# A change to a kernel

A Trainium2 kernel in raw Bass. Each change is traced through the code before it is run; then its result is given, and at the end why.

## The inputs

The reference program's inputs, by name, type and shape:

~~~text
x: float32 [3327, 128]
adj: float32 [3327, 3327]
L0_gnn_W: float32 [128, 128]
L0_gnn_b: float32 [128]
L1_gnn_cmt_weight: float32 [4096, 1]
L1_gnn_W: float32 [128, 128]
L1_gnn_a1: float32 [128, 1]
L1_gnn_a2: float32 [128, 1]
L2_gnn_node_weight: float32 [256, 128]
L2_gnn_node_bias: float32 [128]
L2_gnn_edge_weight: float32 [128, 128]
L2_gnn_edge_bias: float32 [128]
L3_gnn_gat_W: float32 [3, 128, 128]
L3_gnn_gat_a: float32 [3, 256, 1]
L3_gnn_edge_Wih: float32 [384, 128]
L3_gnn_edge_Whh: float32 [384, 128]
L3_gnn_edge_bih: float32 [384]
L3_gnn_edge_bhh: float32 [384]
L3_gnn_node_Wih: float32 [384, 128]
L3_gnn_node_Whh: float32 [384, 128]
L3_gnn_node_bih: float32 [384]
L3_gnn_node_bhh: float32 [384]
~~~

## The kernel

This version passes the check below. Parts that the changes do not touch are left out, as marked.

~~~python
from contextlib import ExitStack
import concourse.bass as bass
from concourse import mybir
from concourse.alu_op_type import AluOpType as ALU
ACT = mybir.ActivationFunctionType
AX = mybir.AxisListType
F32, BF16, F16, I8, I32 = (mybir.dt.float32, mybir.dt.bfloat16, mybir.dt.float16, mybir.dt.int8, mybir.dt.int32)
N, F = 3327, 128
P = 128
TILES = -(-N // P)
NP = TILES * P
GROUPS = TILES // 2
PAIRS = GROUPS // 2
GW = 2 * P
CHUNKS = GROUPS
CW = 2 * GW
HEADS = 3
ALPHA = 0.2
EPS = 1e-5
NO_EDGE = -127.0
CODE = 2.0 ** 46
PAD_SCORE = -1e38
MAX_WIDTH = 512
BLOCKS = [(o, min(MAX_WIDTH, NP - o)) for o in range(0, NP, MAX_WIDTH)]
G3 = 3 * F
VR = 6 * HEADS
def program(nc, d, out):
    ctx = ExitStack()
    with ctx:
        def sb(name, shape, dt=F32):
            return ctx.enter_context(nc.sbuf_tensor(name, shape, dt))
        def sem(name):
            return ctx.enter_context(nc.semaphore(name))
# ... lines 34 to 40 left out
        V = shared[0:VR, :]
        ring = sb("ring", [P, CHUNKS, CW])
        Pb = sb("Pb", [P, 2, 2, NP])
# ... lines 44 to 83 left out
        cols = sb("cols", [P, 16, TILES])
        rs, sd, D, dg, mn, nf1, zs, std, rstd, ndg, npos, fin, mean, var, diff, nneg = (cols[:, k, :] for k in range(16))
        m2 = sb("m2", [P, 2, 2])
        um = sb("um", [P, 2, 2])
        nm = sb("nm", [P, 2, 2])
        rz = sb("rz", [P, 2, 2])
        row = sb("row", [1, 4])
        flag = sb("flag", [1, 4], I32)
        ps = ctx.enter_context(nc.psum_tensor("ps", [P, 8, MAX_WIDTH], F32))
        def UA(par):
            return ps[:, par, 0:GW]
        def UP(par):
            return ps[:, 2 + par, 0:GW]
        def UN(par):
            return ps[:, 4 + par, 0:GW]
        def Z(par):
            return ps[:, 6 + par, 0:GW].rearrange("p (a f) -> p a f", a=2)
        def TB(k):
            return ps[:, 2 + k, :]
        def GT(par):
            return ps[:, 4 + 2 * par:6 + 2 * par, :]
        xT_kept = nc.dram_tensor("xT_kept", [P, NP], F32, kind="Internal").ap()
        ncodes = nc.dram_tensor("ncodes", [GROUPS, P, 2, NP], I8, kind="Internal").ap()
        codes = nc.dram_tensor("codes", [GROUPS, P, 2, NP], I8, kind="Internal").ap()
# ... lines 108 to 127 left out
        staged = sem("staged")
        hstaged = sem("hstaged")
        mask_done = sem("mask_done")
        u_done = sem("u_done")
        u_out = sem("u_out")
        z_done = sem("z_done")
        z_out = sem("z_out")
        y_done = sem("y_done")
        st_done = sem("st_done")
        mv_done = sem("mv_done")
        x_done = sem("x_done")
        turned = sem("turned")
        xT_done = sem("xT_done")
        cols_done = sem("cols_done")
        e_done = sem("e_done")
        e_out = sem("e_out")
        wk_in = sem("wk_in")
        s_done = sem("s_done")
        shifted = sem("shifted")
        leaky = sem("leaky")
        e_leaky = sem("e_leaky")
        p_done = sem("p_done")
        t_done = sem("t_done")
        q_done = sem("q_done")
        es_zero = sem("es_zero")
        mm_done = sem("mm_done")
        rz_done = sem("rz_done")
        pre_done = sem("pre_done")
        th_done = sem("th_done")
        gv = sem("gv")
        cand_done = sem("cand_done")
        n_done = sem("n_done")
        gru_done = sem("gru_done")
        un_out = sem("un_out")
        ncode_in = sem("ncode_in")
        ncoded = sem("ncoded")
        ncode_out = sem("ncode_out")
        spilled = sem("spilled")
        em_done = sem("em_done")
        em_out = sem("em_out")
        em_leaky = sem("em_leaky")
        nblock_in = [sem(f"nblock_in{b}") for b in range(4)]
        nstep = sem("nstep")
        xT_back = sem("xT_back")
        sync_passed = sem("sync_passed")
        vector_passed = sem("vector_passed")
        out_done = sem("out_done")
        block = ctx.enter_context(nc.Block())
        class Places:
            def __init__(self, order, buffers):
                self.order, self.buffers, self.lag = order, buffers, len(buffers) - 1
                assert len(order) == 2 * CHUNKS
            def at(self, par, c):
                return self.order[par * CHUNKS + c]
            def sbuf(self, par, c):
                return self.buffers[self.at(par, c)]
            def psum(self, par, c):
                return TB(self.at(par, c))
            def earlier(self, base, g, par, c):
                k = par * CHUNKS + c
                back = next(n for n in range(1, 2 * CHUNKS) if self.order[k - n] == self.order[k])
                if is_(g, 0) and back > c:
                    return base * CHUNKS
                return (base + g) * CHUNKS + c + 1 - back
        flat = lambda a: a[:].rearrange("p a n -> p (a n)")
        four_places = Places([0, 1, 2, 3] * 3 + [0, 1, 2] + [0, 1, 2, 3] * 2 + [0, 1, 2],
                             [qt[:, 0], qt[:, 1], flat(stage), flat(hstage)])
        two_places = Places([0, 1] * CHUNKS, [qt[:, 0], qt[:, 1]])
        nblock = hstage[:].rearrange("p a n -> p (a n)").bitcast(I8).rearrange("p (q w) -> p q w", q=4)
        class Cells:
            def __init__(self, space):
                cells = space[:, 4 * F:16 * F].rearrange("p (k a f) -> p k a f", k=6, a=2)
                self.pre = space[:, 0:4 * F].rearrange("p (a f) -> p a f", a=2)
                self.hn, self.inn, self.rh, self.cand, self.n, self.hm = (cells[:, k] for k in range(6))
        one_space = Cells(work)
        two_spaces = [Cells(ring[:, 4 * par:4 * par + 4].rearrange("p c w -> p (c w)")) for par in range(2)]
        USES = ((GROUPS + 1) // 2, GROUPS // 2)
        CONSTS = 4 + 4 * HEADS
        W_ALL = 16 * 19
        NB = len(BLOCKS)
        NSTEPS = 1 + 2 * NB
        def groups(eng, body):
            body(0, 0, 0)
            body(1, 1, 0)
            with eng.Fori(0, (GROUPS - 3) // 2) as i:
                body(i * 2 + 2, 0, i + 1)
                body(i * 2 + 3, 1, i + 1)
            body(GROUPS - 1, 0, GROUPS // 2)
        def is_(g, k):
            return isinstance(g, int) and g == k
        def either(eng, section):
            eng.wait_ge(flag_ready, 1)
            negative = eng.value_load(flag[0:1, 0:1], min_val=0, max_val=1)
            with eng.If(negative):
                section(True)
            with eng.Else():
                section(False)
        def passed(eng, s):
            eng.sem_inc(s, 1)
        def ge(eng, s, value):
            if not isinstance(value, int) or value > 0:
                eng.wait_ge(s, value)
        @block.sync
        def _(sp):
# ... lines 232 to 236 left out
            for e in range(2):
                k += [(gb[:, e, 0:3].rearrange("p a f -> p (a f)"), d["gbi"][e:e + 1].to_broadcast([P, G3])),
                      (stage[:, e], d["gbh"][e:e + 1, 0:2 * F].to_broadcast([P, 2 * F])),
                      (gb[:, e, 3], d["gbh"][e:e + 1, 2 * F:].to_broadcast([P, F]))]
            assert 16 * len(k) == W_ALL
            for dst, src in k:
                sp.dma_start(dst, src).then_inc(weights_in, 16)
            def nat_load(g, par):
                sp.dma_start(Pb[:, par], d["adj"][g]).then_inc(nat_in[par], 16)
            def nat(g, par, n):
                if not is_(g, 0) and not is_(g, GROUPS - 1):
                    sp.wait_ge(diag_done, g)
                    passed(sp, sync_passed)
                    sp.wait_ge(summed, g * 2)
                    passed(sp, sync_passed)
                    nat_load(g + 1, 1 - par)
                sp.wait_ge(coded, g + 1)
                passed(sp, sync_passed)
                sp.dma_start(codes[g], code[:, par]).then_inc(code_out[par], 16)
# ... lines 256 to 258 left out
            def ring_group(pas, g, free, before):
                for c in range(CHUNKS):
                    sp.wait_ge(free, before + c + 1)
                    if c == 0 or pas == 3:
                        passed(sp, sync_passed)
                    sp.dma_start(ring[:, c], d["adjT"][g, :, c]).then_inc(ring_in[c], 16)
            def ring_pass(pas):
                with sp.Fori(0, GROUPS) as g:
                    ring_group(pas, g, ring_free, (g + pas * GROUPS) * CHUNKS)
            def code_load(unit, g, par):
                ge(sp, s_done, (unit * GROUPS + g) * 2 if is_(g, 0) else (unit * GROUPS + g - 1) * 2)
                passed(sp, sync_passed)
                sp.dma_start(code[:, par], codes[g]).then_inc(code_in[par], 16)
# ... lines 272 to 288 left out
            def heads(negative):
                if negative:
                    sp.sem_inc(ncode_out, 16)
                    with sp.Fori(0, GROUPS) as g:
                        sp.wait_ge(ncoded, g * 2 + 2)
                        passed(sp, sync_passed)
                        sp.dma_start(Pb[:, 0], d["adj"][bass.ds(g, 1)].rearrange("o p a n -> (o p) a n")).then_inc(ncode_in, 16)
                        sp.wait_ge(ncoded, g * 2 + 4)
                        passed(sp, sync_passed)
# ... lines 298 to 301 left out
                with sp.Fori(0, HEADS) as k:
                    def head_group(g, par, n):
# ... lines 304 to 307 left out
                        if negative:
                            for tt in range(2):
                                for b, (o_, w) in enumerate(BLOCKS):
# ... lines 311 to 313 left out
                                    elif is_(g, 0) and tt == 0:
                                        sp.wait_ge(s_done, (k + 1) * TILES)
                                    else:
                                        sp.wait_ge(nstep, (t - 1) * NSTEPS + 2 * (b + NB - 4) + 3)
# ... lines 318 to 323 left out
                if negative:
                    sp.wait_ge(s_done, (HEADS + 1) * TILES)
                    sp.dma_start(xT[:], xT_kept).then_inc(spilled, 16)
                    sp.wait_ge(spilled, 32)
# ... lines 328 to 335 left out
        def _(pool):
            g_ = nc.gpsimd
            g_.memset(ones[:], 1.0).then_inc(consts, 1)
            pool.wait_ge(consts, 1)
            g_.affine_select(out=ident[:], in_=ones[:], compare_op=ALU.is_equal, fill=0.0, base=0,
                             pattern=[[-1, P]], channel_multiplier=1).then_inc(consts, 1)
            for k in range(2 * HEADS):
                g_.affine_select(out=sel[:, k], in_=ones[0:VR], compare_op=ALU.is_ge, fill=0.0, base=-3 * k,
                                 pattern=[[0, P]], channel_multiplier=1).then_inc(consts, 1)
            pool.wait_ge(consts, 2 + 2 * HEADS)
            for k in range(2 * HEADS):
                g_.affine_select(out=sel[:, k], in_=sel[:, k], compare_op=ALU.is_ge, fill=0.0, base=3 * k + 2,
                                 pattern=[[0, P]], channel_multiplier=-1).then_inc(consts, 1)
            g_.tensor_copy(identb[:], ident[:]).then_inc(consts, 1)
            g_.tensor_scalar(nident[:], ident[:], NO_EDGE, 0.0, ALU.mult, ALU.add).then_inc(consts, 1)
            pool.wait_ge(xs_done, TILES)
            def stage_x(g, par, n):
                if not is_(g, 0):
                    ge(pool, u_done, g - 1)
                g_.tensor_copy(stage[:, par].rearrange("p (a f) -> p a f", a=2),
                               xs[:, bass.ds(g * 2, 2)]).then_inc(staged, 1)
# ... lines 357 to 359 left out
            def stage_l3(g, par, n):
                if not is_(g, 0):
                    pool.wait_ge(z_done, 2 + 3 * GROUPS + g - 1)
                g_.tensor_copy(hstage[:, par], xT[:, bass.ds(g * GW, GW)])
                g_.tensor_tensor(stage[:, par].rearrange("p (a f) -> p a f", a=2), x[:, bass.ds(g * 2, 2)],
                                 ndg[:, bass.ds(g * 2, 2), None].to_broadcast([P, 2, F]), ALU.mult)
                g_.tensor_tensor(gstage[:, par], gs[:, bass.ds(g * 2, 2), 0:VR],
                                 npos[:, bass.ds(g * 2, 2), None].to_broadcast([P, 2, VR]), ALU.mult)
                op = g_.tensor_tensor(nstage[:, par], gs[:, bass.ds(g * 2, 2), VR // 2:],
                                      nneg[:, bass.ds(g * 2, 2), None].to_broadcast([P, 2, VR]), ALU.mult)
                op.then_inc(staged, 1)
# ... lines 371 to 380 left out
            def stage_gru(g, par, n):
                if not is_(g, 0):
                    pool.wait_ge(u_done, 7 * GROUPS + g - 1)
                g_.tensor_copy(stage[:, par].rearrange("p (a f) -> p a f", a=2),
                               es[:, bass.ds(g * 2, 2)]).then_inc(staged, 1)
                if not is_(g, 0):
                    pool.wait_ge(z_done, 2 + 7 * GROUPS + g - 1)
                g_.tensor_copy(hstage[:, par], xT[:, bass.ds(g * GW, GW)]).then_inc(hstaged, 1)
            groups(pool, stage_gru)
        @block.scalar
        def _(act):
            A_ = nc.scalar.activation
            def copy_u(seq, g, par, scale=1.0):
                act.wait_ge(u_done, seq * GROUPS + g + 1)
                act.wait_ge(z_done, seq * GROUPS + g + (2 if is_(g, 0) else 1))
                return A_(ub[:, par], UA(par), ACT.Copy, scale=scale)
            def roots(layer):
                act.wait_ge(mv_done, layer + 1)
                A_(std[:, :], var[:, :], ACT.Sqrt, bias=epsc[:], scale=1 / F).then_inc(root, 1)
            def turn_copies(first):
                for b, (o_, w) in enumerate(BLOCKS):
                    act.wait_ge(turned, first + b + 1)
                    A_(xT[:, o_:o_ + w], ps[:, b % 4, 0:w], ACT.Copy).then_inc(xT_done, 1)
            def score_copies(before):
                for b, (o_, w) in enumerate(BLOCKS):
                    act.wait_ge(e_done, before + b + 1)
                    A_(ebc[:, o_:o_ + w], ps[:, 4 + b % 2, 0:w], ACT.Copy, scale=1 / CODE).then_inc(e_out, 1)
            def sums(g, par, n):
                act.wait_ge(nat_in[par], (n + 1) * 16)
                for tt in range(2):
                    ge(act, summed, g * 2 + tt)
                    A_(ps[:].rearrange("p a b -> p (a b)")[:, 0:NP], Pb[:, par, tt], ACT.Copy,
                       accum_out=rs[:, bass.ds(g * 2 + tt, 1)]).then_inc(summed, 1)
            groups(act, sums)
            act.wait_ge(summed, TILES)
            act.wait_ge(consts, 1)
            A_(sd[:, :], rs[:, :], ACT.Sqrt, bias=ones[:, 0:1]).then_inc(root, 1)
            groups(act, lambda g, par, n: copy_u(0, g, par).then_inc(u_out, 1))
            roots(0)
            turn_copies(0)
            score_copies(0)
            act.wait_ge(small, F1_READY)
            def probs(g, par, n):
                for tt in range(2):
                    t = g * 2 + tt
                    act.wait_ge(s_done, t + 1)
                    f = nf1[:, bass.ds(t, 1)]
                    A_(um[:, par, tt:tt + 1], m2[:, par, tt:tt + 1], ACT.Identity, bias=f)
                    A_(Pb[:, par, tt], Pb[:, par, tt], ACT.Identity, bias=f).then_inc(shifted, 1)
                    act.wait_ge(leaky, t + 1)
                    A_(Pb[:, par, tt], Pb[:, par, tt], ACT.Exp, bias=nm[:, par, tt:tt + 1], scale=-1.0,
                       accum_out=zs[:, bass.ds(t, 1)]).then_inc(p_done, 1)
                if not is_(g, 0):
                    copy_u(1, g - 1, 1 - par).then_inc(u_out, 1)
            groups(act, probs)
            copy_u(1, GROUPS - 1, 0).then_inc(u_out, 1)
            roots(1)
            def copies2(g, par, n):
                copy_u(2, g, par)
                A_(upb[:, par], UP(par), ACT.Copy).then_inc(u_out, 1)
            groups(act, copies2)
            roots(2)
            turn_copies(NB)
            def gru_tanh(e, g, w):
                act.wait_ge(pre_done, e * GROUPS + g + 1)
                A_(w.pre, w.pre, ACT.Tanh, scale=0.5).then_inc(th_done, 1)
            def gru_cand(e, g, w):
                act.wait_ge(cand_done, e * GROUPS + g + 1)
                A_(w.n, w.cand, ACT.Tanh).then_inc(n_done, 1)
            def copies3(g, par, n):
                if not is_(g, 0):
                    gru_tanh(0, g - 1, one_space)
                    gru_cand(0, g - 1, one_space)
                copy_u(3, g, par)
                A_(V[:, bass.ds(g * GW, GW)], UP(par)[0:VR], ACT.Copy).then_inc(u_out, 1)
            groups(act, copies3)
            gru_tanh(0, GROUPS - 1, one_space)
            gru_cand(0, GROUPS - 1, one_space)
            with act.Fori(0, HEADS) as k:
                act.wait_ge(s_done, (k + 1) * TILES)
                score_copies((k + 1) * NB)
                def head_probs(g, par, n):
                    for tt in range(2):
                        act.wait_ge(s_done, (k + 1) * TILES + g * 2 + tt + 1)
                        A_(Pb[:, par, tt], Pb[:, par, tt], ACT.Exp, bias=m2[:, par, tt:tt + 1], scale=-1.0,
                           accum_out=zs[:, bass.ds(g * 2 + tt, 1)]).then_inc(p_done, 1)
                    if not is_(g, 0):
                        copy_u(k + 4, g - 1, 1 - par).then_inc(u_out, 1)
                groups(act, head_probs)
                copy_u(k + 4, GROUPS - 1, 0).then_inc(u_out, 1)
            def copies4(g, par, n):
                copy_u(7, g, par, scale=1.0 / HEADS).then_inc(u_out, 1)
                if not (is_(g, 0) or is_(g, 1)):
                    gru_cand(1, g - 2, two_spaces[par])
                if not is_(g, 0):
                    gru_tanh(1, g - 1, two_spaces[1 - par])
            groups(act, copies4)
            gru_cand(1, GROUPS - 2, two_spaces[1])
            gru_tanh(1, GROUPS - 1, two_spaces[0])
# ... lines 480 to 482 left out
        def _(pe):
# ... lines 484 to 493 left out
            def product(seq, g, par, mats):
                pe.wait_ge(u_out, seq * GROUPS + g + 1)
                pe.wait_ge(z_out, seq * GROUPS + g + (2 if is_(g, 0) else 1))
                for tt in range(2):
                    for k, (u, w) in enumerate(mats(par)):
                        last = mm(Z(par)[:, tt], lhsT=u[:, tt * P:(tt + 1) * P], rhs=w, start=(k == 0),
                                  stop=(k == len(mats(par)) - 1))
                last.then_inc(z_done, 1)
            def u_finished(count):
                pe.wait_ge(ring_free, (count + 1) * CHUNKS)
                pe.sem_inc(u_done, 1)
            def turn(first, before):
                for b, (o_, w) in enumerate(BLOCKS):
                    pe.wait_ge(x_done, first + (o_ + w) // P)
                    if b >= 4:
                        pe.wait_ge(xT_done, before + b - 3)
                    for q in range(w // P):
                        last = nc.tensor.transpose(ps[:, b % 4, q * P:(q + 1) * P], x[:, o_ // P + q], ident[:])
                    last.then_inc(turned, 1)
            def scores(weight, src, before, ready=None):
                for b, (o_, w) in enumerate(BLOCKS):
                    if ready is not None:
                        pe.wait_ge(xT_done, ready + b + 1)
                    ge(pe, e_out, before + b - 1)
                    mm(ps[:, 4 + b % 2, 0:w], lhsT=weight, rhs=src[:, o_:o_ + w], start=True,
                       stop=True).then_inc(e_done, 1)
            pe.wait_ge(xs_done, TILES)
            def dense0(g, par, n):
                for c in range(CHUNKS):
                    if c == CHUNKS - 1:
                        pe.wait_ge(staged, g + 1)
                        for tt in range(2):
                            mm(UA(par)[:, tt * P:(tt + 1) * P], lhsT=stage[:, par, tt * P:(tt + 1) * P], rhs=ident[:],
                               start=False, stop=False)
                    pe.wait_ge(ring_in[c], (g + 1) * 16)
                    for jj in range(2):
                        last = mm(UA(par), lhsT=xs[:, 2 * c + jj], rhs=ring[:, c, jj * GW:(jj + 1) * GW],
                                  start=(c == 0 and jj == 0), stop=(c == CHUNKS - 1 and jj == 1))
                    last.then_inc(ring_free, 1)
                    if c == 1 and not is_(g, 0):
                        product(0, g - 1, 1 - par, lambda q: [(ub[:, q], W0[:])])
                u_finished(g + 1)
            groups(pe, dense0)
            product(0, GROUPS - 1, 0, lambda q: [(ub[:, q], W0[:])])
            def attention(seq, unit, w, places):
                base = unit * GROUPS
                def turn_chunk(g, par, c):
                    k = (base + g) * CHUNKS + c
                    if c == 0:
                        pe.wait_ge(p_done, (base + g) * 2 + 2)
                    ge(pe, q_done, places.earlier(base, g, par, c))
                    for jj in range(2):
                        for tt in range(2):
                            last = nc.tensor.transpose(places.psum(par, c)[:, (2 * jj + tt) * P:(2 * jj + tt + 1) * P],
                                                       Pb[:, par, tt, (2 * c + jj) * P:(2 * c + jj + 1) * P], ident[:])
                    last.then_inc(t_done, 1)
                def use_chunk(g, par, c):
                    pe.wait_ge(q_done, (base + g) * CHUNKS + c + 1)
                    for jj in range(2):
                        last = mm(UA(par), lhsT=x[:, 2 * c + jj], rhs=places.sbuf(par, c)[:, jj * GW:(jj + 1) * GW],
                                  start=(c == 0 and jj == 0), stop=(c == CHUNKS - 1 and jj == 1))
                    last.then_inc(mm_done, 1)
                    if c == CHUNKS - 1:
                        pe.wait_ge(mm_done, (base + g + 1) * CHUNKS)
                        pe.sem_inc(u_done, 1)
                def body(g, par, n):
                    for c in range(CHUNKS):
                        turn_chunk(g, par, c)
                        if c >= places.lag:
                            use_chunk(g, par, c - places.lag)
                        elif not is_(g, 0):
                            use_chunk(g - 1, 1 - par, CHUNKS - places.lag + c)
                        if c == 5 and not is_(g, 0):
                            product(seq, g - 1, 1 - par, lambda q: [(ub[:, q], w)])
                groups(pe, body)
                for c in range(CHUNKS - places.lag, CHUNKS):
                    use_chunk(GROUPS - 1, 0, c)
                product(seq, GROUPS - 1, 0, lambda q: [(ub[:, q], w)])
            turn(0, 0)
            pe.wait_ge(small, WREP_READY)
            scores(wrep[:], xT, 0, ready=0)
            for t in range(TILES):
                last = mm(ps[:, 6, t:t + 1], lhsT=xT[:, t * P:(t + 1) * P], rhs=w12[:, 0:1], start=True, stop=True)
            last.then_inc(cols_done, 1)
            attention(1, 0, W1[:], four_places)
            pe.wait_ge(x_done, 2 * TILES)
            pe.wait_ge(small, X16_READY)
            def layer2(negative):
                sums = lambda q: ([(ub[:, q], W2[:, 0]), (upb[:, q], W2[:, 1])] +
                                  ([(unb[:, q], W2[:, 2])] if negative else []))
                def product2(g, par):
                    if negative:
                        pe.wait_ge(un_out, g + 1)
                    product(2, g, par, sums)
                def dense2(g, par, n):
                    for c in range(CHUNKS):
                        pe.wait_ge(ring_in[c], (g + 1 + GROUPS) * 16)
                        pe.wait_ge(mask_done, g * CHUNKS + c + 1)
                        for jj in range(2):
                            cut = slice(jj * GW, (jj + 1) * GW)
                            first, final = (c == 0 and jj == 0), (c == CHUNKS - 1 and jj == 1)
                            for to, m in ((UP(par), mask), (UN(par), nmask))[:1 + negative]:
                                for k in range(2):
                                    mm(to, lhsT=x16[:, 2 * c + jj, k], rhs=m[:, (c + par) % 2, cut],
                                       start=first and k == 0, stop=final and k == 1)
                            last = mm(UA(par), lhsT=x[:, 2 * c + jj], rhs=ring[:, c, cut], start=first, stop=final)
                        last.then_inc(ring_free, 1)
                        if c == 1 and not is_(g, 0):
                            product2(g - 1, 1 - par)
                    u_finished(GROUPS + g + 1)
# ... lines 604 to 614 left out
            def gate_products(seq, e, g, par):
                pe.wait_ge(u_out, seq * GROUPS + g + 1)
                pe.wait_ge(z_out, seq * GROUPS + g + (2 if is_(g, 0) else 1))
                for tt in range(2):
                    cut = slice(tt * P, (tt + 1) * P)
                    gt = GT(par)[:, tt]
                    mm(gt[:, G3:4 * F], lhsT=hstage[:, par, cut], rhs=gru[:, 2 * e + 1, 2 * F:], start=True, stop=True)
                    mm(gt[:, 2 * F:G3], lhsT=ub[:, par, cut], rhs=gru[:, 2 * e, 2 * F:], start=True, stop=True)
                    mm(gt[:, 0:2 * F], lhsT=ub[:, par, cut], rhs=gru[:, 2 * e, 0:2 * F], start=True, stop=False)
                    last = mm(gt[:, 0:2 * F], lhsT=hstage[:, par, cut], rhs=gru[:, 2 * e + 1, 0:2 * F], start=False,
                              stop=True)
                last.then_inc(z_done, 1)
            def layer3(negative):
                masked = ((mask, 0, gstage), (nmask, VR // 2, nstage))[:1 + negative]
                def dense3(g, par, n):
                    for c in range(CHUNKS):
# ... lines 631 to 639 left out
                        for jj in range(2):
                            cut = slice(jj * GW, (jj + 1) * GW)
                            first, final = (c == 0 and jj == 0), (c == CHUNKS - 1 and jj == 1)
                            for m, at, _ in masked:
                                mm(UP(par)[0:VR], lhsT=gs[:, 2 * c + jj, at:at + VR], rhs=m[:, (c + par) % 2, cut],
                                   start=first and at == 0, stop=final and m is masked[-1][0])
                            last = mm(UA(par), lhsT=x[:, 2 * c + jj], rhs=ring[:, c, cut], start=first, stop=final)
                        last.then_inc(ring_free, 1)
# ... lines 648 to 654 left out
            def heads(negative):
                with pe.Fori(0, HEADS) as k:
                    pe.wait_ge(wk_in, k + 1)
                    scores(selk[:, 0], V, (k + 1) * NB)
                    if negative:
                        pe.wait_ge(e_out, (k + 2) * NB)
                        for b, (o_, w) in enumerate(BLOCKS):
                            if b >= 2:
                                pe.wait_ge(em_out, k * NB + b - 1)
                            mm(ps[:, 4 + b % 2, 0:w], lhsT=selk[:, 1], rhs=V[:, o_:o_ + w], start=True,
                               stop=True).then_inc(em_done, 1)
                    attention(k + 4, k + 1, wk[:], two_places if negative else four_places)
            either(pe, heads)
            def node(g, par, n):
                pe.wait_ge(staged, 2 * GROUPS + g + 1)
                for tt in range(2):
                    cut = slice(tt * P, (tt + 1) * P)
                    last = nc.tensor.transpose(UA(par)[:, cut], stage[:, par, cut], ident[:])
                last.then_inc(u_done, 1)
                if not is_(g, 0):
                    pe.wait_ge(hstaged, g)
                    gate_products(7, 1, g - 1, 1 - par)
# ... lines 677 to 681 left out
        def _(ve):
            v = nc.vector
            steps = [0]
            def step(ins):
                ins.then_inc(small, 1)
                steps[0] += 1
                ve.wait_ge(small, steps[0])
# ... lines 689 to 700 left out
            def scan(g, par, n):
                ve.wait_ge(nat_in[par], (n + 1) * 16)
                ge(ve, diag_done, g)
                v.tensor_reduce(mn[:, bass.ds(g * 2, 2)], Pb[:, par], AX.X, ALU.min)
                ge(ve, code_out[par], n * 16)
                v.tensor_scalar(code[:, par], Pb[:, par], 0.0, NO_EDGE, ALU.is_le, ALU.mult).then_inc(coded, 1)
                for tt in range(2):
                    op = v.tensor_tensor(hb[:, tt], Pb[:, par, tt, bass.ds(g * GW + tt * P, P)], ident[:], ALU.mult)
                op.then_inc(diag_prod, 1)
                ve.wait_ge(coded, g + 1)
# ... lines 711 to 732 left out
            def tile(a, t):
                return a[:, bass.ds(t, 1)].rearrange("p o f -> p (o f)")
            def column(a, t):
                return a[:, bass.ds(t, 1)]
            def statistics(layer, g):
                ve.wait_ge(y_done, layer * GROUPS + g + 1)
                passed(ve, vector_passed)
                for tt in range(2):
                    op = v.bn_stats(tile(stats, g * 2 + tt), tile(y, g * 2 + tt))
                op.then_inc(st_done, 1)
            def residual(seq, layer, g):
                ve.wait_ge(z_out, 2 + seq * GROUPS + g + 1)
                v.tensor_tensor(y[:, bass.ds(g * 2, 2)], hb[:], x[:, bass.ds(g * 2, 2)], ALU.add).then_inc(y_done, 1)
                statistics(layer, g)
# ... lines 747 to 750 left out
                v.tensor_tensor(var[:, :], stats[:, :, 2], stats[:, :, 5], ALU.add)
                step(v.tensor_tensor(diff[:, :], a, b, ALU.subtract))
                v.tensor_scalar(mean[:, :], mean[:, :], 0.5, None, ALU.mult)
                step(v.scalar_tensor_tensor(diff[:, :], diff[:, :], F / 4, diff[:, :], ALU.mult, ALU.mult))
                v.tensor_tensor(var[:, :], var[:, :], diff[:, :], ALU.add).then_inc(mv_done, 1)
                ve.wait_ge(root, layer + 2)
                step(v.reciprocal(rstd[:, :], std[:, :]))
                for t in range(TILES):
                    v.tensor_scalar(tile(x, t), tile(y, t), column(mean, t), column(rstd, t), ALU.subtract,
                                    ALU.mult).then_inc(x_done, 1)
            def finish0(g, par, n):
                ve.wait_ge(z_done, 2 + g + 1)
                for tt in range(2):
                    op = v.scalar_tensor_tensor(hb[:, tt], Z(par)[:, tt], column(D, g * 2 + tt), b0[:], ALU.mult, ALU.add)
                op.then_inc(z_out, 1)
                ve.wait_ge(z_out, 2 + g + 1)
                v.scalar_tensor_tensor(y[:, bass.ds(g * 2, 2)], hb[:], 0.0, x[:, bass.ds(g * 2, 2)], ALU.max,
                                       ALU.add).then_inc(y_done, 1)
                statistics(0, g)
            groups(ve, finish0)
            norm(0)
            def attention(unit, times_A, finish, negative=False):
                base = unit * GROUPS
                places = two_places if negative else four_places
                def negative_scores(g, par, tt):
                    t = ((unit - 1) * GROUPS + g) * 2 + tt
                    for b, (o_, w) in enumerate(BLOCKS):
                        q = (b + tt * NB) % 4
                        uses = [(i + j * NB) % 4 for j in range(2) for i in range(NB)]
                        before = uses[:b + tt * NB].count(q)
                        ve.wait_ge(nblock_in[q], (((unit - 1) * GROUPS + g) * uses.count(q) + before + 1) * 16)
                        tmp = stage[:].rearrange("p a n -> p (a n)")[:, 0:w]
                        v.scalar_tensor_tensor(tmp, nblock[:, q, 0:w], -CODE, xT[:, o_:o_ + w], ALU.mult,
                                               ALU.subtract).then_inc(nstep, 1)
                        ve.wait_ge(nstep, t * NSTEPS + 2 * b + 2)
                        v.tensor_tensor(Pb[:, par, tt, o_:o_ + w], Pb[:, par, tt, o_:o_ + w], tmp, ALU.min).then_inc(nstep, 1)
                        ve.wait_ge(nstep, t * NSTEPS + 2 * b + 3)
                    v.tensor_reduce(m2[:, par, tt:tt + 1], Pb[:, par, tt], AX.X, ALU.min).then_inc(s_done, 1)
                def score(g, par, n, tt):
                    t = (base + g) * 2 + tt
                    if tt == 0:
                        ve.wait_ge(code_in[par], (unit * USES[par] + n + 1) * 16)
                    if is_(g, 0) and tt == 0 and times_A:
                        ve.wait_ge(e_leaky, unit * NB)
                    passed(ve, vector_passed)
                    v.tensor_tensor_reduce(Pb[:, par, tt], code[:, par, tt], ebc[:], -CODE, 3e38, ALU.add, ALU.min,
                                           m2[:, par, tt:tt + 1]).then_inc(nstep if negative else s_done, 1)
                    if negative:
                        ve.wait_ge(nstep, ((unit - 1) * TILES + g * 2 + tt) * NSTEPS + 1)
                        negative_scores(g, par, tt)
                def leaky_relu(g, par, tt):
                    t = g * 2 + tt
                    ve.wait_ge(shifted, t + 1)
                    v.scalar_tensor_tensor(nm[:, par, tt:tt + 1], um[:, par, tt:tt + 1], ALPHA, um[:, par, tt:tt + 1],
                                           ALU.mult, ALU.min)
                    v.scalar_tensor_tensor(Pb[:, par, tt], Pb[:, par, tt], ALPHA, Pb[:, par, tt], ALU.mult,
                                           ALU.min).then_inc(leaky, 1)
                def copy_chunk(g, par, c):
                    k = (base + g) * CHUNKS + c
                    ve.wait_ge(t_done, k + 1)
                    ge(ve, mm_done, places.earlier(base, g, par, c))
                    dst, src = places.sbuf(par, c), places.psum(par, c)
                    if times_A:
                        ve.wait_ge(ring_in[c], ((unit - 1) * GROUPS + g + 1 + 3 * GROUPS) * 16)
                        op = v.tensor_tensor(dst, src, ring[:, c], ALU.mult)
                    else:
                        op = v.tensor_copy(dst, src)
                    op.then_inc(q_done, 1)
                    if times_A:
                        ve.wait_ge(q_done, k + 1)
                        ve.sem_inc(ring_free_v, 1)
                def body(g, par, n):
                    score(g, par, n, 0)
                    if not is_(g, 0):
                        for c in range(CHUNKS):
                            copy_chunk(g - 1, 1 - par, c)
                            if c == 3:
                                score(g, par, n, 1)
                            if c == 4 and not times_A:
                                leaky_relu(g, par, 0)
                            if c == 7 and not times_A:
                                leaky_relu(g, par, 1)
                            if c == 9 and not is_(g, 1):
                                finish(g - 2, par)
                    else:
                        score(g, par, n, 1)
                        if not times_A:
                            leaky_relu(g, par, 0)
                            leaky_relu(g, par, 1)
                groups(ve, body)
                for c in range(CHUNKS):
                    copy_chunk(GROUPS - 1, 0, c)
                    if c == 8:
                        finish(GROUPS - 2, 1)
                finish(GROUPS - 1, 0)
            ve.wait_ge(cols_done, 1)
            step(v.tensor_scalar(nf1[:, :], ps[:, 6, 0:TILES], -1.0, None, ALU.mult))
            check(steps[0], F1_READY)
            ve.wait_ge(e_out, NB)
            step(v.memset(ebc[:, N:NP], PAD_SCORE / CODE))
            def finish1(g, par):
                ve.wait_ge(z_done, 2 + GROUPS + g + 1)
                ge(ve, rz_done, g)
                v.reciprocal(rz[:, par], zs[:, bass.ds(g * 2, 2)]).then_inc(rz_done, 1)
                ve.wait_ge(rz_done, g + 1)
                for tt in range(2):
                    op = v.tensor_scalar(hb[:, tt], Z(par)[:, tt], rz[:, par, tt:tt + 1], 0.0, ALU.mult, ALU.max)
                op.then_inc(z_out, 1)
                residual(1, 1, g)
            attention(0, False, finish1)
            norm(1)
            ve.wait_ge(x_done, 2 * TILES)
            step(v.tensor_copy(x16[:, :, 0], x[:]))
            step(v.tensor_tensor(x16[:, :, 1], x[:], x16[:, :, 0], ALU.subtract))
            check(steps[0], X16_READY)
            def masks(pas, g, par, c, negative):
                k = (pas * GROUPS + g) * CHUNKS + c
                ve.wait_ge(ring_in[c], (g + 1 + pas * GROUPS) * 16)
                ve.wait_ge(ring_free, k + CHUNKS - 1)
                if negative:
                    v.tensor_scalar(nmask[:, (c + par) % 2], ring[:, c], 0.0, None, ALU.is_lt)
                v.tensor_scalar(mask[:, (c + par) % 2], ring[:, c], 0.0, None, ALU.is_gt).then_inc(mask_done, 1)
            def finish2(g, par):
                ve.wait_ge(z_done, 2 + 2 * GROUPS + g + 1)
                for tt in range(2):
                    op = v.scalar_tensor_tensor(hb[:, tt], b2[:], column(dg, g * 2 + tt), Z(par)[:, tt], ALU.mult, ALU.add)
                op.then_inc(z_out, 1)
                residual(2, 2, g)
            def layer2(negative):
                def copy_un(g, par):
                    if negative:
                        ve.wait_ge(u_done, 2 * GROUPS + g + 1)
                        v.tensor_copy(unb[:, par], UN(par)).then_inc(un_out, 1)
                def body2(g, par, n):
                    for c in range(CHUNKS):
                        masks(1, g, par, c, negative)
                        if c == 0 and not is_(g, 0):
                            copy_un(g - 1, 1 - par)
                        if c == 6 and not is_(g, 0):
                            finish2(g - 1, 1 - par)
                groups(ve, body2)
# ... lines 892 to 906 left out
            def gru_a(seq, e, g, par, w, before):
                ve.wait_ge(z_done, 2 + seq * GROUPS + g + 1)
                ge(ve, gru_done, before)
                bias = gb[:, e].rearrange("p a f -> p (a f)")
                gt = GT(par)
                def b_(lo, hi):
                    return bias[:, None, lo:hi].to_broadcast([P, 2, hi - lo])
                v.tensor_tensor(w.pre, gt[:, :, 0:2 * F], b_(0, 2 * F), ALU.add).then_inc(pre_done, 1)
                v.tensor_tensor(w.hn, gt[:, :, G3:4 * F], b_(G3, 4 * F), ALU.add)
                v.tensor_tensor(w.inn, gt[:, :, 2 * F:G3], b_(2 * F, G3), ALU.add).then_inc(z_out, 1)
            def gru_b(seq, e, g, w):
                k = e * GROUPS + g
                ve.wait_ge(th_done, k + 1)
                ve.wait_ge(z_out, 2 + seq * GROUPS + g + 1)
                v.scalar_tensor_tensor(w.rh, w.pre[:, :, 0:F], 1.0, w.hn, ALU.add, ALU.mult).then_inc(gv, 1)
                ve.wait_ge(gv, k * 4 + 1)
                v.scalar_tensor_tensor(w.cand, w.rh, 0.5, w.inn, ALU.mult, ALU.add).then_inc(cand_done, 1)
            def gru_c(e, g, w, base):
                k = e * GROUPS + g
                ve.wait_ge(n_done, k + 1)
# ... lines 927 to 936 left out
            def layer3(negative):
                def body3(g, par, n):
                    for c in range(CHUNKS):
                        masks(2, g, par, c, negative)
                        if not is_(g, 0):
                            if c == 4:
                                gru_a(3, 0, g - 1, 1 - par, one_space, g - 1)
                            if c == 7:
                                gru_b(3, 0, g - 1, one_space)
                            if c == 10:
                                gru_c(0, g - 1, one_space, x)
                groups(ve, body3)
# ... lines 949 to 953 left out
            def heads(negative):
                if negative:
                    ve.sem_inc(ncoded, 2)
                    with ve.Fori(0, GROUPS) as g:
                        ve.wait_ge(ncode_in, (g + 1) * 16)
                        ve.wait_ge(ncode_out, g * 16 + 16)
                        v.tensor_scalar(code[:, 0], Pb[:, 0], 0.0, NO_EDGE, ALU.is_ge, ALU.mult).then_inc(ncoded, 1)
                        ve.wait_ge(ncoded, g * 2 + 3)
                        for tt in range(2):
# ... lines 963 to 966 left out
                with ve.Fori(0, HEADS) as k:
# ... lines 968 to 980 left out
                    def finish_head(g, par):
                        ve.wait_ge(z_done, 2 + (k + 4) * GROUPS + g + 1)
                        ve.wait_ge(rz_done, (k + 1) * GROUPS + g)
                        v.reciprocal(rz[:, par], zs[:, bass.ds(g * 2, 2)]).then_inc(rz_done, 1)
                        ve.wait_ge(rz_done, (k + 1) * GROUPS + g + 1)
                        for tt in range(2):
                            op = v.scalar_tensor_tensor(tile(es, g * 2 + tt), Z(par)[:, tt], rz[:, par, tt:tt + 1],
                                                        tile(es, g * 2 + tt), ALU.mult, ALU.add)
                        op.then_inc(z_out, 1)
                    attention(k + 1, True, finish_head, negative)
            either(ve, heads)
            def node_stats(g):
                ve.wait_ge(gru_done, GROUPS + g + 1)
                passed(ve, vector_passed)
                for tt in range(2):
                    op = v.bn_stats(tile(stats, g * 2 + tt), tile(y, g * 2 + tt))
                op.then_inc(st_done, 1)
            def body4(g, par, n):
                early = is_(g, 0) or is_(g, 1)
                if not early:
                    gru_c(1, g - 2, two_spaces[par], y)
                if not is_(g, 0):
                    gru_b(7, 1, g - 1, two_spaces[1 - par])
                if not early:
                    node_stats(g - 2)
                gru_a(7, 1, g, par, two_spaces[par], GROUPS if early else GROUPS + g - 1)
# ... lines 1007 to 1013 left out
def check(got, want):
    assert got == want, (got, want)
WREP_READY = 5
MIN_READY = 7
F1_READY = 16
X16_READY = 22
GS_READY = 31
def kernel(**inputs):
# ... lines 1022 to 1024 left out
    def get(name):
        return np.asarray(inputs[name])
# ... lines 1027 to 1050 left out
    d = {k[3:]: nc.dram_tensor(k, a.shape, mybir.dt.from_np(a.dtype), kind="ExternalInput").ap()
         for k, a in arrays.items()}
    out = nc.dram_tensor("out", (N, F), F32, kind="ExternalOutput").ap()
# ... lines 1054 to 1056 left out
~~~

## The check

Each version is built for the chip and then run in the instruction-level simulator with its race detector on. The run must end, and the outputs must be finite and agree with the reference within bounds. A version can fail by a data race, a semaphore race, a deadlock, NaN or inf, wrong values, a read of memory that it has not written, or a refusal by the build. The simulator fills memory that was never written with NaN and refuses most reads of bytes that still belong to an earlier tile.

## Change 1, to the kernel above

~~~diff
--- before.py
+++ after.py
@@ -149,6 +149,7 @@
         p_done = sem("p_done")
         t_done = sem("t_done")
         q_done = sem("q_done")
+        q_done_s = sem("q_done_s")
         es_zero = sem("es_zero")
         mm_done = sem("mm_done")
         rz_done = sem("rz_done")
@@ -183,12 +184,30 @@
                 return self.buffers[self.at(par, c)]
             def psum(self, par, c):
                 return TB(self.at(par, c))
+            def back(self, par, c):
+                k = par * CHUNKS + c
+                return next(n for n in range(1, 2 * CHUNKS) if self.order[k - n] == self.order[k])
             def earlier(self, base, g, par, c):
-                k = par * CHUNKS + c
-                back = next(n for n in range(1, 2 * CHUNKS) if self.order[k - n] == self.order[k])
+                back = self.back(par, c)
                 if is_(g, 0) and back > c:
                     return base * CHUNKS
                 return (base + g) * CHUNKS + c + 1 - back
+        SCALAR_COPIES = (3, 6, 9, 12)
+        VECTOR_COPIES = [c for c in range(CHUNKS) if c not in SCALAR_COPIES]
+        def wait_copied(eng, unit, g, c):
+            if isinstance(unit, int) and unit == 0:
+                s, own = (q_done_s, SCALAR_COPIES) if c in SCALAR_COPIES else (q_done, VECTOR_COPIES)
+                eng.wait_ge(s, g * len(own) + list(own).index(c) + 1)
+            else:
+                eng.wait_ge(q_done, GROUPS * len(VECTOR_COPIES) + ((unit - 1) * GROUPS + g) * CHUNKS + c + 1)
+        def wait_bank(eng, unit, g, par, c, places):
+            back = places.back(par, c)
+            if c >= back:
+                wait_copied(eng, unit, g, c - back)
+            elif not is_(g, 0):
+                wait_copied(eng, unit, g - 1, c - back + CHUNKS)
+            elif not isinstance(unit, int):
+                wait_copied(eng, unit, -1, CHUNKS - 1)
         flat = lambda a: a[:].rearrange("p a n -> p (a n)")
         four_places = Places([0, 1, 2, 3] * 3 + [0, 1, 2] + [0, 1, 2, 3] * 2 + [0, 1, 2],
                              [qt[:, 0], qt[:, 1], flat(stage), flat(hstage)])
@@ -420,19 +439,41 @@
             turn_copies(0)
             score_copies(0)
             act.wait_ge(small, F1_READY)
+            def copy_chunk1(g, par, c):
+                act.wait_ge(t_done, g * CHUNKS + c + 1)
+                ge(act, mm_done, four_places.earlier(0, g, par, c))
+                A_(four_places.sbuf(par, c), four_places.psum(par, c), ACT.Copy).then_inc(q_done_s, 1)
+            def shift(g, par, tt):
+                t = g * 2 + tt
+                act.wait_ge(s_done, t + 1)
+                f = nf1[:, bass.ds(t, 1)]
+                A_(um[:, par, tt:tt + 1], m2[:, par, tt:tt + 1], ACT.Identity, bias=f)
+                A_(Pb[:, par, tt], Pb[:, par, tt], ACT.Identity, bias=f).then_inc(shifted, 1)
+            def prob(g, par, tt):
+                t = g * 2 + tt
+                act.wait_ge(leaky, t + 1)
+                A_(Pb[:, par, tt], Pb[:, par, tt], ACT.Exp, bias=nm[:, par, tt:tt + 1], scale=-1.0,
+                   accum_out=zs[:, bass.ds(t, 1)]).then_inc(p_done, 1)
             def probs(g, par, n):
-                for tt in range(2):
-                    t = g * 2 + tt
-                    act.wait_ge(s_done, t + 1)
-                    f = nf1[:, bass.ds(t, 1)]
-                    A_(um[:, par, tt:tt + 1], m2[:, par, tt:tt + 1], ACT.Identity, bias=f)
-                    A_(Pb[:, par, tt], Pb[:, par, tt], ACT.Identity, bias=f).then_inc(shifted, 1)
-                    act.wait_ge(leaky, t + 1)
-                    A_(Pb[:, par, tt], Pb[:, par, tt], ACT.Exp, bias=nm[:, par, tt:tt + 1], scale=-1.0,
-                       accum_out=zs[:, bass.ds(t, 1)]).then_inc(p_done, 1)
-                if not is_(g, 0):
-                    copy_u(1, g - 1, 1 - par).then_inc(u_out, 1)
+                shift(g, par, 0)
+                if is_(g, 0):
+                    shift(g, par, 1)
+                    prob(g, par, 0)
+                    prob(g, par, 1)
+                    return
+                if not is_(g, 1):
+                    copy_u(1, g - 2, par).then_inc(u_out, 1)
+                copy_chunk1(g - 1, 1 - par, SCALAR_COPIES[0])
+                shift(g, par, 1)
+                copy_chunk1(g - 1, 1 - par, SCALAR_COPIES[1])
+                prob(g, par, 0)
+                copy_chunk1(g - 1, 1 - par, SCALAR_COPIES[2])
+                prob(g, par, 1)
+                copy_chunk1(g - 1, 1 - par, SCALAR_COPIES[3])
             groups(act, probs)
+            copy_u(1, GROUPS - 2, 1).then_inc(u_out, 1)
+            for c in SCALAR_COPIES:
+                copy_chunk1(GROUPS - 1, 0, c)
             copy_u(1, GROUPS - 1, 0).then_inc(u_out, 1)
             roots(1)
             def copies2(g, par, n):
@@ -541,14 +582,14 @@
                     k = (base + g) * CHUNKS + c
                     if c == 0:
                         pe.wait_ge(p_done, (base + g) * 2 + 2)
-                    ge(pe, q_done, places.earlier(base, g, par, c))
+                    wait_bank(pe, unit, g, par, c, places)
                     for jj in range(2):
                         for tt in range(2):
                             last = nc.tensor.transpose(places.psum(par, c)[:, (2 * jj + tt) * P:(2 * jj + tt + 1) * P],
                                                        Pb[:, par, tt, (2 * c + jj) * P:(2 * c + jj + 1) * P], ident[:])
                     last.then_inc(t_done, 1)
                 def use_chunk(g, par, c):
-                    pe.wait_ge(q_done, (base + g) * CHUNKS + c + 1)
+                    wait_copied(pe, unit, g, c)
                     for jj in range(2):
                         last = mm(UA(par), lhsT=x[:, 2 * c + jj], rhs=places.sbuf(par, c)[:, jj * GW:(jj + 1) * GW],
                                   start=(c == 0 and jj == 0), stop=(c == CHUNKS - 1 and jj == 1))
@@ -772,6 +813,7 @@
             def attention(unit, times_A, finish, negative=False):
                 base = unit * GROUPS
                 places = two_places if negative else four_places
+                own = range(CHUNKS) if times_A else VECTOR_COPIES
                 def negative_scores(g, par, tt):
                     t = ((unit - 1) * GROUPS + g) * 2 + tt
                     for b, (o_, w) in enumerate(BLOCKS):
@@ -817,28 +859,28 @@
                         op = v.tensor_copy(dst, src)
                     op.then_inc(q_done, 1)
                     if times_A:
-                        ve.wait_ge(q_done, k + 1)
+                        wait_copied(ve, unit, g, c)
                         ve.sem_inc(ring_free_v, 1)
                 def body(g, par, n):
                     score(g, par, n, 0)
-                    if not is_(g, 0):
-                        for c in range(CHUNKS):
-                            copy_chunk(g - 1, 1 - par, c)
-                            if c == 3:
-                                score(g, par, n, 1)
-                            if c == 4 and not times_A:
-                                leaky_relu(g, par, 0)
-                            if c == 7 and not times_A:
-                                leaky_relu(g, par, 1)
-                            if c == 9 and not is_(g, 1):
-                                finish(g - 2, par)
-                    else:
+                    if is_(g, 0):
                         score(g, par, n, 1)
                         if not times_A:
                             leaky_relu(g, par, 0)
                             leaky_relu(g, par, 1)
+                        return
+                    for c in own:
+                        copy_chunk(g - 1, 1 - par, c)
+                        if c == 2:
+                            score(g, par, n, 1)
+                        if c == 5 and not times_A:
+                            leaky_relu(g, par, 0)
+                        if c == 8 and not times_A:
+                            leaky_relu(g, par, 1)
+                        if c == 10 and not is_(g, 1):
+                            finish(g - 2, par)
                 groups(ve, body)
-                for c in range(CHUNKS):
+                for c in own:
                     copy_chunk(GROUPS - 1, 0, c)
                     if c == 8:
                         finish(GROUPS - 2, 1)
~~~

### Trace

1. Hunks in order.
 - Semaphore `q_done_s` is added.
 - `Places.back` is split out of `earlier`. `SCALAR_COPIES = (3, 6, 9, 12)` and `VECTOR_COPIES` (nine chunks: 0,1,2,4,5,7,8,10,11) appear, with `wait_copied` and `wait_bank` over `q_done`/`q_done_s`.
 - Scalar engine: `copy_chunk1` (PSUM banks 2-5 to `qt`, `stage`, `hstage`), `shift`, `prob`, a reordered `probs`, and a new epilogue. `copy_u` moves one group later.
 - Tensor engine: `turn_chunk` uses `wait_bank`, `use_chunk` uses `wait_copied`.
 - Vector engine: `own` list; the `q_done` wait under `times_A` is changed; `body` and the epilogue copy only `own` chunks, with new places for score, leaky and finish.

2. Constants: N=3327 gives TILES=26, NP=3328, GROUPS=13, CHUNKS=13 and 7 blocks. The order list has 15+8+3=26 entries. Par 0 reads 0,1,2,3,0,1,2,3,0,1,2,3,0. Par 1 reads 1,2,0,1,2,3,0,1,2,3,0,1,2. `back` is 3,3,3,7 then 4 for par 0, and 4,4,3,3,3,7 then 4 for par 1. Negative list indices wrap, as in the old expression.

3. Are the counts right? In unit 0 the vector engine raises `q_done` nine times a group, 117 in all, and the scalar engine raises `q_done_s` four times a group. `wait_copied` for group 0, chunk 4 waits `q_done >= 0*9+3+1 = 4`, and copies 0,1,2,4 are the first four. Chunk 6 waits `q_done_s >= 2`. Group 5, chunk 12 waits `q_done_s >= 24`. Each semaphore has one incrementing engine in the printed code. In head 0, group 0, chunk 0, `wait_bank` calls `wait_copied(unit, -1, 12)`: 117 + (0-1)*13 + 13 = 117, exactly the total at the end of unit 0. The term is negative only as an intermediate. At k=1 it gives 286 = 117+169, which also matches. The counts close.

4. Can the scalar engine and the vector engine meet in one PSUM bank? A bank gets its next chunk only after `wait_bank` sees the previous occupant copied. Group 0: chunk 7 (bank 5) waits for scalar chunk 3; chunk 8 (bank 2) waits for vector chunk 4. Simultaneous copies are of different live banks. A transpose and a copy in one bank are separated by `t_done` and `wait_bank`. This closes. The scalar copy is fp32 PSUM to fp32 SBUF, legal for that engine.

5. Can `q_done_s` copies overwrite a place still read? `ge(act, mm_done, four_places.earlier(0, g, par, c))`: for g=0, c=6 the value is 3, so chunk 2, the previous user of place 2, has been multiplied. For par 1, c=3 back is 3, giving g*13+1, chunk 0 of that group, which has place 1. It closes. `stage` and `hstage` at first use follow `t_done`, and the tensor engine's matmuls complete in program order, after `dense0`.

6. Does the new order deadlock? Trip g=1 on the scalar engine: shift(1,0); copy 3 of group 0 needs `t_done >= 4`; shift(1,1) needs `s_done >= 4`, given after vector copy 2. Copy 6 needs transposes to chunk 6, which need chunk 2 copied and use of chunk 2. prob(1,0) needs leaky after vector copy 5. Copy 9 needs chunk 5 copied and use_chunk(5). prob(1,1) needs leaky after vector copy 8, whose `mm_done` value 5 needs chunk 4 used at transpose 7, and that needs scalar chunk 3 for the bank. No cycle appears. Middle trip g=6: copy_u(4) needs `u_done` from use_chunk(4,12), issued in the tensor body 5 at c=2 after transposes 0..2; the scalar chunk 12 of group 4 was issued at the end of probs(5). product(4) at c=5 of body 5 then runs, and finish(4) at vector c=10 of body 6 finds it. The last trip ends with copy_u(11), four copies of group 12, copy_u(12), which agree with the tensor engine's tail.

7. What ordering disappeared with the vector engine's copy of chunk 12? The old loop ran `for c in range(CHUNKS)` and `copy_chunk` held `ve.wait_ge(t_done, k + 1)`. With c=12 that proved that every transpose of group g-1 had finished reading `Pb[:, 1-par]`. The next body begins `score(g, par, n, 0)`, which writes `Pb[:, par, tt]` over that same buffer. Now the last own chunk is 11.

8. Trip by hand. Vector body(1) copies group 0 chunks 0,1,2, scores (1,1), then 4,5, leaky, 7,8, leaky, 10, 11. Chunk 11 waits `t_done >= 12` and `mm_done >= 8`. No finish runs at g=1. Then body(2) issues `v.tensor_tensor_reduce(Pb[:, par, tt], ...)` with par 0, tt 0, over all 3328 columns. Meanwhile the tensor engine, after transposing chunk 11 of group 0, does use_chunk(8), then turn_chunk(0,0,12), reading `Pb[:, 0, 0, 3072:3328]` and raising `t_done` to 13.

9. Does another wait order the two? score(2,0) waits `code_in[0]` only. Its DMA comes from `code_load`, which waits `s_done >= (g-1)*2 = 2`, and `s_done` is raised by the vector engine itself. The leaky waits on `shifted` reach shift(1,1) on the scalar engine, which stands after copy 3 of group 0, so they carry `t_done >= 4`. The scalar engine's wait for `t_done >= 13` is in `copy_chunk1(g - 1, 1 - par, 12)`, issued last in probs(1), and the vector engine waits on nothing from it before score(2,0). `mm_done >= 8` was raised before turn 12 was issued. Sync lines around `code_load` are partly left out, but the printed load waits on no transpose count.

10. Does this repeat and is the other tile safe? Middle trip g=6: score(6,0) writes Pb[0,0] while chunk 12 of group 4 is known only to 11 by that last copy; finish(3) in body 5 waits on product(3), which the tensor engine issues at c=5 of body 4, before chunk 12 of group 4. So it repeats through g=12. score(g,1) comes after vector copies 0..2 of group g-1, whose `t_done` covers chunk 12 of g-2; tile 1 is ordered. In the heads `own` is the full range, so units 1-3 keep their order.

11. Forecast: a write-after-read hazard on `Pb[:, par, 0]`, columns 3072-3327, between the vector score of group g and the tensor transpose of chunk 12 of group g-2, first at g=2. It is unordered on every schedule, even if timing gives correct data. The race detector should report it. No earlier fault was found in counts, banks or progress.

Verdict before the run: it fails with a data race (chance of passing: 6 in 100).

### Result

The version failed with a data race.

~~~text
RaceCondition: Single-core race (core 0)
WRITE(Pb) without proper synchronization with prior op READ(Pb) which is PE instruction #521, but this WRITE is only synchronized with PE instructions through #518.
Prior Instruction I-3501 :  PE Matmult wait:S[q_done]>=7 out=[dt.float32@ps_set+1024:[[4096, 128], [1, 128]]] in=[dt.float32@ident_set:[[128, 128], [1, 128]], dt.float32@Pb_set+3072:[[13312, 128], [1, 128]]] start_tensor_calc=True stop_tensor_calc=True is_transpose=True tile_size=(128, 128) tile_position=(0, 0) 
Current Instruction I-9283 : DVE TENSOR_TENSOR_REDUCE_ADD_MIN out=[dt.float32@Pb_set:[[13312, 128], [1, 3328]], dt.float32@m2_set:[[4, 128], [1, 1]]] in=[dt.int8@code_set:[[13312, 128], [1, 3328]], dt.float32@ebc_set:[[3328, 128], [1, 3328]], 300000000000000000000000000000000000000, -70368744177664] isa_opcode=174 verify=True op_name=TENSOR_TENSOR_REDUCE_ADD_MIN rd1_en=True subdim=0 shape=CustomDveShape.TTSS imm2=0.0 row=1 perf_max=0 stateful=False 
~~~

## Trying a fix

Steps 7 to 9 found this fault. PE #521 is chunk 12's first transpose of group 0 (`Pb` offset 3072; `q_done>=7` is vector chunk 8); #518 is chunk 11's last transpose, all that `t_done >= 12` gives I-9283, the group 2 score.

~~~diff
--- before.py
+++ after.py
@@ -833,4 +833,6 @@
                     if tt == 0:
                         ve.wait_ge(code_in[par], (unit * USES[par] + n + 1) * 16)
+                    if tt == 0 and not times_A:
+                        ge(ve, t_done, (g - 1) * CHUNKS)
                     if is_(g, 0) and tt == 0 and times_A:
                         ve.wait_ge(e_leaky, unit * NB)
~~~

For group 2 the wait is `t_done >= 13`, which includes chunk 12 of group 0; later groups follow, and groups 0 and 1 skip it. No cycle appears: that transpose needs vector chunk 8 for its bank and `use_chunk(8)`, both supplied before `body(g)`, and the `product` ahead of it needs only the start of `probs(g - 1)`. The remaining risk is a second race in the new scalar order or in left-out lines. Chance of passing: 87 in 100.

The patched version passed the check.

The run confirms that `ge(ve, t_done, (g - 1) * CHUNKS)` lets the version pass; it was not run on a chip. The patch cures the fault: the first score of group g waits for the transposes up to group g-2, the same count that the vector engine's old wait for chunk 12 gave. No other printed place needs it. In the forecast, "needs only the start of `probs(g - 1)`" is false: `product` also has `pe.wait_ge(z_out, ...)`, met by an earlier finish.

## Why change 1 failed

A buffer may be overwritten once its last reader is known to be done. Before the change, `ve.wait_ge(t_done, k + 1)` in the vector engine's own last copy proved that. The Trainium skill's page "Trainium Architecture — The Big Picture" calls unsynced access by independent engines a real hazard. Whether a chip would return wrong data depends on timing, and it was not run there.

The trace in hindsight. The forecast was right. Steps 7 to 9 decided it: the last vector copy, the count one chunk short, and score(2,0) as the write. The message settles the step 9 doubt about the partly left-out sync lines for this trip. Recounted, steps 7 to 9 hold. The recurrence up to g=12 in step 10 is reasoned from printed lines and was not run separately; its word on the heads touches code partly left out, and the passing of the patched version does not contradict it. The run of the patched version showed no second fault.

To carry over. When copies are shared out to another engine, list what each removed wait also protected: here the last chunk's `t_done` wait was what let the same engine overwrite the transposes' source `Pb`.
